# A change to a kernel

A Trainium2 kernel in Tile. Each change is traced through the code before it is run; then its result is given, and at the end why.

## The inputs

From the reference program:

~~~python
kernel_name = 'mk_adaln_d2_jaxref_r8_fb59f9'
~~~

The reference program's inputs, by name, type and shape:

~~~text
L0_attn_x: float32 [32, 256, 128]
L0_attn_w_dk: float32 [128, 128]
L0_attn_b_dk: float32 [128]
L0_attn_w_dv: float32 [128, 128]
L0_attn_b_dv: float32 [128]
L0_attn_w_uk: float32 [128, 128]
L0_attn_b_uk: float32 [128]
L0_attn_w_uv: float32 [128, 128]
L0_attn_b_uv: float32 [128]
L0_attn_w_o: float32 [128, 128]
L0_attn_b_o: float32 [128]
L0_ffn_gate_w: float32 [128, 8]
L0_ffn_w1: float32 [8, 128, 512]
L0_ffn_w2: float32 [8, 512, 128]
L0_ffn_w3: float32 [8, 128, 512]
L0_c: float32 [32, 128]
L0_wmod: float32 [128, 768]
L1_attn_in_proj_w: float32 [512, 128]
L1_attn_out_proj_w: float32 [128, 256]
L1_attn_conv_w_f: float32 [256, 4]
L1_attn_conv_b_f: float32 [256]
L1_attn_x_proj_w_f: float32 [40, 256]
L1_attn_dt_w_f: float32 [256, 8]
L1_attn_dt_b_f: float32 [256]
L1_attn_A_log_f: float32 [256, 16]
L1_attn_D_f: float32 [256]
L1_attn_conv_w_b: float32 [256, 4]
L1_attn_conv_b_b: float32 [256]
L1_attn_x_proj_w_b: float32 [40, 256]
L1_attn_dt_w_b: float32 [256, 8]
L1_attn_dt_b_b: float32 [256]
L1_attn_A_log_b: float32 [256, 16]
L1_attn_D_b: float32 [256]
L1_attn_ln1_g: float32 [128]
L1_attn_ln1_b: float32 [128]
L1_attn_ln_g: float32 [128]
L1_attn_ln_b: float32 [128]
L1_attn_kan_coef: float32 [2, 128, 128, 8]
L1_ffn_gate_w: float32 [128, 8]
L1_ffn_gate_b: float32 [8]
L1_ffn_w1: float32 [8, 128, 512]
L1_ffn_b1: float32 [8, 512]
L1_ffn_w2: float32 [8, 512, 128]
L1_ffn_b2: float32 [8, 128]
L1_c: float32 [32, 128]
L1_wmod: float32 [128, 768]
~~~

## The kernel

This version passes the check below. Parts that the changes do not touch are left out, as marked.

~~~python
# ... lines 1 to 3 stand in the diff
import concourse.bacc as bacc
import concourse.bass as bass
import concourse.tile as tile
from concourse import mybir
from concourse.bass_utils import run_bass_kernel_spmd
from concourse.masks import make_identity, make_upper_triangular
F32 = mybir.dt.float32
U32 = mybir.dt.uint32
AF = mybir.ActivationFunctionType
ALU = mybir.AluOpType
AX = mybir.AxisListType
PSUM = bass.MemoryType.PSUM
DRAM = bass.MemoryType.DRAM
P = 128
D = 128
T = 256
H = 16
DH = 8
HP = 32
E = 8
FF = 512
# ... lines 25 to 32 stand in the diff
DS = 16
DTR = 8
DC = 4
CG = P // DS
RG = 32
NQ = RG // CG
GRID = 8
MOD = 6 * D
SA, CA, GA, SB, CB, GB = range(6)
ROUND = 12582912.0
BIG = 1.0e30
MANUAL = {mybir.EngineType.PE, mybir.EngineType.Activation, mybir.EngineType.DVE, mybir.EngineType.Pool}
TURN = 6.283185
COLS = {}
for _name, _n in (
    ("b_dk", 1), ("b_dv", 1),
    ("conv_b", 2 * NB), ("D", 2 * NB), ("A_log", 2 * NB * DS),
    ("ln1_g", 1), ("ln1_b", 1), ("ln_g", 1), ("ln_b", 1), ("b1", E * NF),
):
    _at = sum(n for _, n in COLS.values())
    COLS[_name] = (_at, _n)
NCOLS = sum(n for _, n in COLS.values())
def body(ctx: ExitStack, tc: tile.TileContext, a: dict, out: bass.AP):
    nc = tc.nc
    n_b = a["x"].shape[0]
    n_t = n_b * T // P
    n_p = n_b // 2
    def pool(stack, name, bufs=1, space=None):
        return stack.enter_context(tc.tile_pool(name=name, bufs=bufs, **({"space": space} if space else {})))
    const = pool(ctx, "const")
    res = pool(ctx, "res")
    scratch = pool(ctx, "scratch", space=DRAM)
    ident = const.tile([P, P], F32, tag="ident", name="ident")
# ... lines 66 to 72 left out
    def col(name, i=0, n=1):
        at = COLS[name][0] + i
        return cols[:, at : at + n]
    iota_e = const.tile([P, E], F32, tag="iota_e", name="iota_e")
    nc.gpsimd.iota(iota_e[:], pattern=[[1, E]], base=0, channel_multiplier=0, allow_small_or_imprecise_dtypes=True)
    xs = []
# ... lines 79 to 83 left out
    mods = []
    with ExitStack() as st:
        mp = pool(st, "modp", 2)
        mps = pool(st, "modps", 2, PSUM)
        for layer in range(2):
# ... lines 89 to 94 left out
            mod = mp.tile([n_b, MOD], F32, tag="mod", name="mod")
            for half in range(2):
                ps = mps.tile([n_b, MOD // 2], F32, tag="ps", name="ps")
                cut = slice(half * MOD // 2, (half + 1) * MOD // 2)
                nc.tensor.matmul(ps[:], sc[:], wmod[:, cut], start=True, stop=True)
                nc.vector.tensor_copy(mod[:, cut], ps[:])
            for which in (CA, CB):
                cut = mod[:, which * D : (which + 1) * D]
                nc.vector.tensor_scalar(cut, cut, 1.0, None, ALU.add)
            for which in (GA, GB):
                cut = mod[:, which * D : (which + 1) * D]
# ... lines 106 to 109 left out
                nc.scalar.activation(size[:], cut, AF.Abs)
                nc.vector.tensor_scalar(size[:], size[:], 0.25, None, ALU.max)
                nc.vector.tensor_tensor(cut, sign[:], size[:], ALU.mult)
            mod_d = scratch.tile([n_b, MOD], F32, tag=f"mod{layer}", name=f"mod{layer}")
            nc.sync.dma_start(mod_d[:], mod[:])
            mods.append(mod_d)
    def norm(sp, to, src, eps, n=4):
        st6 = sp.tile([P, n, 6], F32, tag="st6", name="st6")
        mv = sp.tile([P, n, 2], F32, tag="mv", name="mv")
        for t in range(n):
            nc.vector.bn_stats(st6[:, t, :], src[:, t, :])
            nc.vector.bn_aggr(mv[:, t, :], st6[:, t, :])
        rstd = sp.tile([P, n], F32, tag="rstd", name="rstd")
        nc.vector.tensor_scalar(rstd[:], mv[:, :, 1], eps, None, ALU.add)
        nc.gpsimd.tensor_tensor(rstd[:], rstd[:], mhalf[:, :n], ALU.pow)
        for t in range(n):
            nc.vector.tensor_scalar(
                to[:, t, :], src[:, t, :], mv[:, t, 0:1], rstd[:, t : t + 1], ALU.subtract, ALU.mult
            )
    def per_row(mod, which, n):
        v = mod[:, :, which * D : (which + 1) * D]
        return v.unsqueeze(2).to_broadcast([P, n, 2, D])
    def tiles(t, n):
        return t.rearrange("p (b t) d -> p b t d", b=n)
# ... lines 134 to 139 stand in the diff
        sp = pool(st, "a_sp", 2)
        ap1 = pool(st, "a_1", 1)
        pp = pool(st, "a_p", 3)
        ps_s = pool(st, "a_pss", 3, PSUM)
        ps_m = pool(st, "a_psm", 2, PSUM)
        wdk, wdv, wuk, wuv, wo = (wa.tile([P, D], F32, tag=n, name=n) for n in ("wdk", "wdv", "wuk", "wuv", "wo"))
        for t, n in ((wdk, "w_dk"), (wdv, "w_dv"), (wuk, "w_uk"), (wuv, "w_uv"), (wo, "w_o")):
            nc.sync.dma_start(t[:], a[n])
        rows = wa.tile([P, 3, D], F32, tag="rows", name="rows")
        nc.sync.dma_start(rows[:].rearrange("p a d -> p (a d)"), a["rows"].partition_broadcast(P))
# ... lines 150 to 154 left out
        for i in range(2):
# ... lines 156 to 160 left out
            padded.append(three)
        cosB = cosT[:].unsqueeze(2).to_broadcast([P, 4, H, DH])
        half = DH // 2
# ... lines 164 to 174 left out
        def heads_transposed(to, pad, bb):
            ps = ps_s.tile([P, 2, 2 * T], F32, tag="s", name="s")
            for g in range(4):
                for t in range(2):
                    src = pad[:, 2 * bb + t, 4 * g : 4 * g + 4, :]
                    at = (g % 2) * T + t * P
                    nc.tensor.transpose(ps[:, g // 2, at : at + P], src.rearrange("p h d -> p (h d)"), ident[:])
            nc.scalar.copy(to[:].rearrange("p g t -> p (g t)"), ps[:].rearrange("p i t -> p (i t)"))
        def prepared(p):
            q_pad, k_pad, v_pad = padded[p % 2]
            mod = sp.tile([P, 2, 3 * D], F32, tag="mod", name="mod")
# ... lines 186 to 194 left out
            hT = sp.tile([P, 512], F32, tag="hT", name="hT")
# ... lines 196 to 199 left out
            for wd, wu, bias, row, which in ((wdk, wuk, "b_dk", 0, "k"), (wdv, wuv, "b_dv", 1, "v")):
# ... lines 201 to 212 left out
                if which == "k":
                    kk = ap1.tile([P, 4, D], F32, tag="kk", name="kk")
# ... lines 215 to 234 left out
        def maxima(b):
# ... lines 236 to 242 left out
            for g in range(4):
                for jp in range(2):
                    sc = unit(jp, g, qT, kT)
                    at = 4 * g + 2 * jp
# ... lines 247 to 258 left out
        def attended(b):
# ... lines 260 to 264 left out
            for g in range(4):
                exs = []
                for jp in range(2):
                    sc = unit(jp, g, kT, qmT)
                    ex = pp.tile([P, 2, 2, T], F32, tag="ex", name="ex")
# ... lines 270 to 284 left out
            for t in range(2):
# ... lines 286 to 291 left out
                nc.vector.tensor_tensor(
                    ao[:, t, :].rearrange("p (h d) -> p h d", d=DH),
                    by_head[:, :, 0:DH],
                    inv[:].unsqueeze(2).to_broadcast([P, H, DH]),
                    ALU.mult,
                )
            yield
            ps = ps_m.tile([P, 512], F32, tag="m", name="m")
            transposed(ps, ao, 2)
            aoT = sp.tile([P, T], F32, tag="aoT", name="aoT")
            nc.scalar.copy(aoT[:], ps[:, :T])
            ps = ps_m.tile([P, 512], F32, tag="m", name="m")
# ... lines 304 to 308 left out
            nc.vector.tensor_tensor(
                y[:],
                ps[:, : 2 * D].rearrange("p (t d) -> p t d", t=2),
                rows[:, 2, :].unsqueeze(1).to_broadcast([P, 2, D]),
                ALU.add,
            )
            ga = ready[b][:, bb, GA * D : (GA + 1) * D].unsqueeze(1).to_broadcast([P, 2, D])
# ... lines 316 to 583 stand in the diff
    with ExitStack() as st:
        wc = pool(st, "wc")
        sp = pool(st, "c_sp", 2)
        one = pool(st, "c_one", 1)
        big = pool(st, "c_big", 6)
        ps_a = pool(st, "c_psa", 1, PSUM)
        ps_u = pool(st, "c_psu", 2, PSUM)
        ps_y = pool(st, "c_psy", 1, PSUM)
        ps_m = pool(st, "c_psm", 1, PSUM)
        y_bank = ps_y.tile([P, 2, T], F32, tag="y", name="y")
        m_bank = ps_m.tile([P, 2, T], F32, tag="m", name="m")
        turns = iter(range(10**6))
# ... lines 596 to 600 left out
        nc.sync.dma_start(taps[:].rearrange("p d n c k -> p (d n c k)"), a["conv_rows"].partition_broadcast(P))
        for d in range(2):
            for n in range(NB):
                nc.gpsimd.tensor_tensor(
                    taps[:, d, n],
                    taps[:, d, n],
                    in_w[:, n * P : (n + 1) * P].unsqueeze(1).to_broadcast([P, DC, P]),
# ... lines 608 to 640 left out
            nc.vector.tensor_scalar(skip[:, i, :], ident[:], col("D", i), None, ALU.mult)
        das = []
        for d in range(2):
            das.append([wc.tile([P, 2, 2, T], F32, tag=f"da{d}{i}", name=f"da{d}{i}") for i in range(3)])
# ... lines 645 to 658 left out
        def vector_of(mod, i):
            return mod[:, i * D : (i + 1) * D].unsqueeze(1).to_broadcast([P, 2, D])
        def row_of(b):
            return xs[b // 2][:, 2 * (b % 2) : 2 * (b % 2) + 2, :]
        def normed(to, src, eps):
            st6 = sp.tile([P, 2, 6], F32, tag="st6", name="st6", bufs=3)
            mv = sp.tile([P, 2, 2], F32, tag="mv", name="mv", bufs=4)
# ... lines 666 to 669 left out
            yield
            rstd = sp.tile([P, 2], F32, tag="rstd", name="rstd", bufs=4)
            off = sp.tile([P, 2], F32, tag="off", name="off", bufs=4)
# ... lines 673 to 675 left out
            nc.gpsimd.tensor_scalar(off[:], off[:], -1.0, None, ALU.mult)
            yield
            for t in range(2):
                nc.scalar.activation(
                    to[:, t, :], src[:, t, :], AF.Identity, scale=rstd[:, t : t + 1], bias=off[:, t : t + 1]
                )
            yield
# ... lines 683 to 690 stand in the diff
            nc.gpsimd.tensor_tensor(h[:], h[:], vector_of(mod, CA), ALU.mult)
            nc.gpsimd.tensor_tensor(h[:], h[:], vector_of(mod, SA), ALU.add)
            yield
            o = one.tile([P, 2, D], F32, tag="o", name="o")
            yield from normed(o, h, 1e-12)
            ps = half_bank()
            transposed(ps, o, 2)
            oT = one.tile([P, T], F32, tag="oT", name="oT")
            nc.scalar.activation(oT[:], ps[:], AF.Identity, scale=col("ln1_g"), bias=col("ln1_b"))
            yield
            sz = sp.tile([P, NB, T], F32, tag="sz", name="sz", bufs=3)
            for n in range(NB):
                ps = half_bank()
                at = DI + n * P
                nc.tensor.matmul(ps[:], in_w[:, at : at + P], oT[:], start=True, stop=True)
                nc.scalar.copy(sz[:, n, :], ps[:])
            yield
            xc = sp.tile([P, 2, NB, T], F32, tag="xc", name="xc")
            for d in range(2):
                for n in range(NB):
                    ps = half_bank()
                    for c in range(DC - 1, -1, -1):
                        s = DC - 1 - c
                        to = ps[:, s:T] if d == 0 else ps[:, 0 : T - s]
                        of = oT[:, 0 : T - s] if d == 0 else oT[:, s:T]
# ... lines 716 to 723 left out
            bc = sp.tile([P, 2, 2, T], F32, tag="bc", name="bc")
            for d in range(2):
                for i in range(2):
                    ps = half_bank()
                    for n in range(NB):
                        nc.tensor.matmul(
# ... lines 730 to 734 left out
                            skip_group_check=True,
# ... lines 736 to 739 left out
            for d in range(2):
                ps = half_bank()
                for n in range(NB):
                    nc.tensor.matmul(
# ... lines 744 to 748 left out
                        skip_group_check=True,
                    )
                nc.scalar.copy(xd[0:DTR, d, :], ps[:DTR, :])
            yield
            dt = sp.tile([P, 2, NB, T], F32, tag="dt", name="dt")
            u = sp.tile([P, 2, NB, T], F32, tag="u", name="u")
            for d in range(2):
                for n in range(NB):
                    ps = half_bank()
                    nc.tensor.matmul(ps[:], dt_w[:, d, n * P : (n + 1) * P], xd[:, d, :], start=True, stop=True)
                    nc.scalar.activation(u[:, d, n, :], ps[:], AF.Abs)
                    nc.scalar.activation(dt[:, d, n, :], ps[:], AF.Relu)
                yield
            nc.scalar.activation(u[:], u[:], AF.Exp, scale=-1.0)
            nc.scalar.activation(u[:], u[:], AF.Ln, bias=1.0)
            yield
            nc.gpsimd.tensor_tensor(dt[:], dt[:], u[:], ALU.add)
# ... lines 766 to 772 stand in the diff
            nc.sync.dma_start(mod[:], mods[1][b, GA * D : (CB + 1) * D].partition_broadcast(P))
            ps = half_bank()
            for t in range(2):
                for i in range(2 * NB):
                    nc.tensor.matmul(
                        ps[:, t * D : (t + 1) * D],
# ... lines 779 to 782 left out
                        skip_group_check=True,
                    )
            om = one.tile([P, 2, D], F32, tag="om", name="om")
            nc.scalar.copy(om[:].rearrange("p t d -> p (t d)"), ps[:])
            yield
            yield from normed(om, om, 1e-12)
# ... lines 789 to 791 left out
            nc.scalar.activation(w[:], ps[:], AF.Identity, scale=turn[:, 0:1], bias=turn[:, 1:2])
            yield
            r = one.tile([P, GRID, T], F32, tag="r", name="r")
            m = one.tile([P, GRID, T], F32, tag="mag", name="mag")
            halves = [slice(i * GRID // 2, (i + 1) * GRID // 2) for i in range(2)]
# ... lines 797 to 811 left out
            for k in range(0, GRID, 2):
                ps = half_bank()
                for t in range(2):
                    for i in (k, k + 1):
                        for j, of in enumerate((m, r)):
                            nc.tensor.matmul(
# ... lines 818 to 822 left out
                                skip_group_check=True,
# ... lines 824 to 890 left out
        def scanned(k):
            e = live[k]
            step = 1 if e.d == 0 else -1
            e.hs = big.tile([P, 4, T], F32, tag="hs", name="hs")
# ... lines 895 to 906 left out
        def gathered(k):
# ... lines 908 to 910 left out
            if k % PER_Y == 0:
                nc.tensor.matmul(
# ... lines 913 to 917 left out
                    skip_group_check=True,
                )
            for i in range(4):
                for of in pair:
                    j, r, p, q = of.groups[i]
                    nc.tensor.matmul(
# ... lines 924 to 928 left out
                        skip_group_check=True,
# ... lines 930 to 932 left out
        def gate_y(i):
            b, at = divmod(i, 2 * NB)
# ... lines 935 to 938 left out
            if at == 2 * NB - 1:
                streams.append(back(b, ready.pop(b)[0], gated.pop(b)))
        with tc.manual_schedule(engines=MANUAL):
            started = 0
            for g in range(-3 - FRONT, n_u + 3 * UNITS):
                while started < n_b and g >= UNITS * started - 3 - FRONT:
                    streams.append(front(started))
# ... lines 946 to 956 left out
                    by_c(g)
                if g % 4 == 2 and 0 <= g - 6 < n_u:
                    gate_y((g - 6) // PER_Y)
                streams[:] = [s for s in streams if next(s, s) is not s]
                if g > n_u + 8 and not streams:
                    break
# ... lines 963 to 968 stand in the diff
        ps_h = pool(st, "d_psh", 2, PSUM)
        w1 = wd.tile([P, E, FF], F32, tag="w1", name="w1")
        nc.sync.dma_start(w1[:], a["w1_1"].rearrange("e d f -> d e f"))
        w2 = wd.tile([P, E, NF, D], F32, tag="w2", name="w2")
        nc.sync.dma_start(w2[:], a["w2_1"].rearrange("e (c f) d -> f e c d", f=P))
        b2 = wd.tile([P, E, D], F32, tag="b2", name="b2")
        nc.sync.dma_start(
            b2[:].rearrange("p e d -> p (e d)"), a["b2"].rearrange("e d -> (e d)").partition_broadcast(P)
        )
        gate_b = wd.tile([P, E], F32, tag="gate_b", name="gate_b")
        nc.sync.dma_start(gate_b[:], a["gate_b1"].partition_broadcast(P))
        iota_s = wd.tile([P, SLOTS], F32, tag="iota_s", name="iota_s")
        nc.gpsimd.iota(
            iota_s[:], pattern=[[1, SLOTS]], base=0, channel_multiplier=0, allow_small_or_imprecise_dtypes=True
        )
        pr = wide(rt)
        nc.vector.tensor_tensor(pr[:], lg[:], gate_b[:].unsqueeze(1).to_broadcast([P, n_t, E]), ALU.add)
        top = thin(rt)
        nc.vector.tensor_reduce(top[:], pr[:], AX.X, ALU.max)
        nc.vector.tensor_tensor(pr[:], pr[:], over_e(top[:], n_t), ALU.subtract)
        nc.scalar.activation(pr[:], pr[:], AF.Exp)
        tot = thin(rt)
        nc.vector.tensor_reduce(tot[:], pr[:], AX.X, ALU.add)
        nc.vector.reciprocal(tot[:], tot[:])
        nc.vector.tensor_tensor(pr[:], pr[:], over_e(tot[:], n_t), ALU.mult)
        gate, hot = first_max(rt, pr)
        run, _, ps = running(rt, ps_m, hot, n_t)
# ... lines 996 to 1053 left out
            ob = sp.tile([CAP, D], F32, tag="ob", name="ob")
# ... lines 1055 to 1059 left out
            gb = sp.tile([P, D], F32, tag="gb", name="gb")
# ... lines 1061 to 1064 left out
                got = sp.tile([P, D], F32, tag="got", name="got")
# ... lines 1066 to 1080 left out
    parts = {
        "b_dk": along(w("L0_attn_b_dk")),
        "b_dv": along(w("L0_attn_b_dv")),
        "ln1_g": along(w("L1_attn_ln1_g")),
        "ln1_b": along(w("L1_attn_ln1_b")),
        "ln_g": along(w("L1_attn_ln_g")),
# ... lines 1087 to 1090 left out
        parts[n] = along(*(w(f"L1_attn_{n}_{d}") for d in both))
# ... lines 1092 to 1165 left out
~~~

## The check

Each version is built for the chip and then run in the instruction-level simulator with its race detector on. The run must end, and the outputs must be finite and agree with the reference within bounds. A version can fail by a data race, a semaphore race, a deadlock, NaN or inf, wrong values, a read of memory that it has not written, or a refusal by the build. The simulator fills memory that was never written with NaN and refuses most reads of bytes that still belong to an earlier tile. Tile gives a tile its slot at its first write; tiles of one tag take their slots in the order in which the code first writes them, while other ready work may be reordered; a deadlock over slots is found when the kernel is built.

## Change 1, to the kernel above

~~~diff
--- before.py
+++ after.py
@@ -1,3 +1,4 @@
+import itertools
 import math
 from contextlib import ExitStack
 import numpy as np
@@ -25,8 +26,10 @@
 NF = FF // P
 CAP = 80
 SLOTS = E * CAP
-CH = 16
-BLOCKS = 2 * CH + E - 1
+CHUNKS = 7 * (4,) + (2, 2)
+BR = 2 * P
+WID = D + 4
+WBUF = 3
 ROW = 2 * FF + NF * D
 DI = 256
 NB = DI // P
@@ -134,6 +137,177 @@
     def transposed(ps, src, n):
         for t in range(n):
             nc.tensor.transpose(ps[:, t * P : (t + 1) * P], src[:, t, :], ident[:])
+    names, named = itertools.count(), ""
+    def over_e(v, n):
+        return v.unsqueeze(2).to_broadcast([P, n, E])
+    def restart(prefix):
+        nonlocal names, named
+        names, named = itertools.count(), prefix
+    def wide(pl, n=n_t):
+        k = f"{named}w{next(names)}"
+        return pl.tile([P, n, E], F32, tag=k, name=k)
+    def thin(pl, n=n_t):
+        k = f"{named}t{next(names)}"
+        return pl.tile([P, n], F32, tag=k, name=k)
+    def first_max(pl, v, n=n_t):
+        m = thin(pl, n)
+        nc.vector.tensor_reduce(m[:], v[:], AX.X, ALU.max)
+        eq = wide(pl, n)
+        nc.vector.tensor_tensor(eq[:], v[:], over_e(m[:], n), ALU.is_equal)
+        at = wide(pl, n)
+        nc.vector.tensor_scalar(at[:], eq[:], -float(E), float(E), ALU.mult, ALU.add)
+        nc.vector.tensor_tensor(at[:], at[:], iota_e[:].unsqueeze(1).to_broadcast([P, n, E]), ALU.add)
+        first = thin(pl, n)
+        nc.vector.tensor_reduce(first[:], at[:], AX.X, ALU.min)
+        nc.vector.tensor_tensor(eq[:], at[:], over_e(first[:], n), ALU.is_equal)
+        return m, eq
+    upper = const.tile([P, P], F32, tag="upper", name="upper")
+    make_upper_triangular(nc, upper[:])
+    ones = const.tile([P, P], F32, tag="ones", name="ones")
+    nc.gpsimd.memset(ones[:], 1.0)
+    def running(pl, ps_m, hot, n):
+        flat_hot = hot[:].rearrange("p t e -> p (t e)")
+        ps = ps_m.tile([P, 512], F32, tag="m", name="m")[:, : n * E]
+        nc.tensor.matmul(ps[:], ones[:], flat_hot, start=True, stop=True)
+        k = f"{named}{next(names)}"
+        tots = pl.tile([P, E, n], F32, tag=f"tots{k}", name=f"tots{k}")
+        nc.vector.tensor_copy(tots[:], ps[:].rearrange("p (t e) -> p e t", e=E))
+        cont = pl.tile([P, E, n], F32, tag=f"cont{k}", name=f"cont{k}")
+        nc.gpsimd.memset(cont[:], 1.0)
+        nc.gpsimd.memset(cont[:, :, 0:1], 0.0)
+        so_far = pl.tile([P, E, n], F32, tag=f"sofar{k}", name=f"sofar{k}")
+        nc.vector.tensor_tensor_scan(
+            so_far[:].rearrange("p e t -> p (e t)"),
+            cont[:].rearrange("p e t -> p (e t)"),
+            tots[:].rearrange("p e t -> p (e t)"),
+            0.0,
+            ALU.mult,
+            ALU.add,
+        )
+        nc.vector.tensor_tensor(tots[:], so_far[:], tots[:], ALU.subtract)
+        ps = ps_m.tile([P, 512], F32, tag="m", name="m")[:, : n * E]
+        nc.tensor.matmul(ps[:], upper[:], flat_hot, start=True, stop=True)
+        return tots, so_far, ps
+    n_tok = n_b * T
+    n_blocks = 2 * n_tok // BR + E - 1
+    layer0 = ctx.enter_context(ExitStack())
+    rc = pool(layer0, "r_const")
+    rh = pool(layer0, "r_h")
+    rt = pool(layer0, "r_t")
+    rs = pool(layer0, "r_s", 2)
+    gate0 = rc.tile([P, E], F32, tag="gate0", name="gate0")
+    nc.sync.dma_start(gate0[:], a["gate_w0"])
+    room = E * n_tok
+    rows_in = scratch.tile([room + BR, WID], F32, tag="rows_in", name="rows_in")
+    rows_out = scratch.tile([2 * n_tok, D], F32, tag="rows_out", name="rows_out")
+    FILL = 16
+    blank = rc.tile([P, FILL, WID], F32, tag="blank", name="blank")
+    nc.gpsimd.memset(blank[:], 0.0)
+    nc.gpsimd.memset(blank[:, :, D : D + 1], float(4 * n_tok))
+    def blanked(part, parts):
+        n = room // P // FILL // parts
+        flat = rows_in[0:room, :].rearrange("(p a k) w -> p a (k w)", p=P, k=FILL)
+        nc.scalar.dma_start(
+            flat[:, part * n : (part + 1) * n, :],
+            blank[:].rearrange("p k w -> p (k w)").unsqueeze(1).to_broadcast([P, n, FILL * WID]),
+        )
+        if part == 0:
+            nc.scalar.dma_start(rows_in[room:, :].rearrange("(p k) w -> p k w", k=2), blank[:, 0:2, :])
+    ids = rc.tile([P, n_t], F32, tag="ids", name="ids")
+    nc.gpsimd.iota(ids[:], pattern=[[P, n_t]], base=0, channel_multiplier=1, allow_small_or_imprecise_dtypes=True)
+    ids2 = rc.tile([P, n_t], F32, tag="ids2", name="ids2")
+    nc.gpsimd.tensor_scalar(ids2[:], ids[:], float(n_tok), None, ALU.add)
+    filled = rc.tile([P, E], F32, tag="filled", name="filled")
+    nc.gpsimd.iota(
+        filled[:], pattern=[[n_tok, E]], base=-1, channel_multiplier=0, allow_small_or_imprecise_dtypes=True
+    )
+    def routed(first, n_rows, ps_m):
+        n = 2 * n_rows
+        k = f"{n}_"
+        hs = [rh.tile([P, n, WID], F32, tag=f"h{i}_{n}", name=f"h{i}_{n}") for i in range(2)]
+        lg = rt.tile([P, n, E], F32, tag=k + "lg", name="lg")
+        for i in range(n // 4):
+            p = first // 2 + i
+            mod = rs.tile([P, 2, 2 * D], F32, tag="mod", name="mod")
+            for j in range(2):
+                nc.sync.dma_start(mod[:, j, :], mods[0][2 * p + j, SB * D : (CB + 1) * D].partition_broadcast(P))
+            h = hs[0][:, 4 * i : 4 * i + 4, 0:D]
+            norm(rs, h, xs[p], 1e-5)
+            yield
+            nc.gpsimd.tensor_tensor(tiles(h, 2), tiles(h, 2), per_row(mod, CB - SB, 2), ALU.mult)
+            nc.gpsimd.tensor_tensor(tiles(h, 2), tiles(h, 2), per_row(mod, 0, 2), ALU.add)
+            yield
+            ps = ps_m.tile([P, 512], F32, tag="m", name="m")
+            transposed(ps, h, 4)
+            hT = rs.tile([P, 512], F32, tag="hT", name="hT")
+            nc.scalar.copy(hT[:], ps[:])
+            nc.scalar.copy(hs[1][:, 4 * i : 4 * i + 4, 0:D], h)
+            yield
+            ps = ps_m.tile([P, 512], F32, tag="m", name="m")
+            for t in range(4):
+                nc.tensor.matmul(
+                    ps[:, t * E : (t + 1) * E], hT[:, t * P : (t + 1) * P], gate0[:], start=True, stop=True
+                )
+            nc.vector.tensor_copy(lg[:, 4 * i : 4 * i + 4, :].rearrange("p t e -> p (t e)"), ps[:, : 4 * E])
+            yield
+        restart(k)
+        mag = wide(rt, n)
+        nc.scalar.activation(mag[:], lg[:], AF.Abs)
+        def multiplier(to, m, base):
+            far = wide(rt, n)
+            nc.vector.tensor_tensor(far[:], mag[:], over_e(m[:], n), ALU.max)
+            diff = wide(rt, n)
+            nc.vector.tensor_tensor(diff[:], lg[:], over_e(m[:], n), ALU.subtract)
+            nc.vector.scalar_tensor_tensor(far[:], far[:], 0.02, diff[:], ALU.mult, ALU.add)
+            nc.vector.tensor_scalar(far[:], far[:], 0.0, None, ALU.is_ge)
+            ex = wide(rt, n)
+            nc.vector.tensor_tensor(ex[:], base[:], over_e(m[:], n), ALU.subtract)
+            nc.scalar.activation(ex[:], ex[:], AF.Exp)
+            nc.vector.tensor_tensor(ex[:], ex[:], far[:], ALU.mult)
+            tot = thin(rt, n)
+            nc.vector.tensor_reduce(tot[:], ex[:], AX.X, ALU.add)
+            nc.vector.reciprocal(to, tot[:])
+        of_t = slice(2 * first, 2 * first + n)
+        for to, of in zip(hs, (ids, ids2)):
+            nc.gpsimd.tensor_copy(to[:, :, D], of[:, of_t])
+        m1, hot1 = first_max(rt, lg, n)
+        yield
+        multiplier(hs[0][:, :, D + 1], m1, lg)
+        yield
+        rest = wide(rt, n)
+        nc.vector.tensor_scalar(rest[:], hot1[:], -BIG, None, ALU.mult)
+        nc.vector.tensor_tensor(rest[:], rest[:], lg[:], ALU.add)
+        m2, hot2 = first_max(rt, rest, n)
+        yield
+        multiplier(hs[1][:, :, D + 1], m2, rest)
+        yield
+        hot = wide(rt, n)
+        nc.vector.tensor_tensor(hot[:], hot1[:], hot2[:], ALU.add)
+        before, so_far, within = running(rt, ps_m, hot, n)
+        nc.vector.tensor_tensor(before[:], before[:], filled[:].unsqueeze(2).to_broadcast([P, E, n]), ALU.add)
+        nc.vector.tensor_tensor(filled[:], filled[:], so_far[:, :, n - 1], ALU.add)
+        at = wide(rt, n)
+        nc.vector.tensor_tensor(
+            at[:], before[:].rearrange("p e t -> p t e"), within.rearrange("p (t e) -> p t e", e=E), ALU.add
+        )
+        rows_at = []
+        for i, hot_i in enumerate((hot1, hot2)):
+            nc.vector.tensor_tensor(hot_i[:], hot_i[:], at[:], ALU.mult)
+            row = thin(rt, n)
+            nc.vector.tensor_reduce(row[:], hot_i[:], AX.X, ALU.add)
+            row_u = rt.tile([P, n], U32, tag=f"{k}row{i}", name=f"{k}row{i}")
+            nc.vector.tensor_copy(row_u[:], row[:])
+            rows_at.append(row_u)
+        yield
+        for t in range(n):
+            for row_u, h in zip(rows_at, hs):
+                nc.gpsimd.indirect_dma_start(
+                    out=rows_in[:],
+                    out_offset=bass.IndirectOffsetOnAxis(ap=row_u[:, t : t + 1], axis=0),
+                    in_=h[:, t, :],
+                    in_offset=None,
+                )
+            yield
     with ExitStack() as st:
         wa = pool(st, "wa")
         pads = pool(st, "pads")
@@ -316,268 +490,143 @@
             nc.gpsimd.tensor_tensor(y[:], y[:], ga, ALU.mult)
             nc.gpsimd.tensor_tensor(x, x, y[:], ALU.add)
         ready, scored = {}, {}
+        behind = []
         def together(*work):
             work = [w for w in work if w is not None]
             while work:
                 work = [w for w in work if next(w, work) is not work]
+                if behind and next(behind[0], behind) is behind:
+                    behind.pop(0)
         together(prepared(0))
         ahead = None
         together(maxima(0))
+        starts = list(itertools.accumulate(CHUNKS, initial=0))
         for b in range(n_b):
+            if b in starts[1:]:
+                behind.append(routed(b - CHUNKS[starts.index(b) - 1], CHUNKS[starts.index(b) - 1], ps_m))
+            if b in range(1, 5):
+                blanked(b - 1, 4)
             p, bb = divmod(b, 2)
             if bb == 0:
                 ahead = prepared(p + 1) if p + 1 < n_p else None
             together(attended(b), maxima(b + 1) if b + 1 < n_b else None, ahead if bb == 0 else None)
-    names = iter(range(1000))
-    def over_e(v, n):
-        return v.unsqueeze(2).to_broadcast([P, n, E])
-    def wide(pl, n=n_t):
-        k = f"w{next(names)}"
-        return pl.tile([P, n, E], F32, tag=k, name=k)
-    def thin(pl, n=n_t):
-        k = f"t{next(names)}"
-        return pl.tile([P, n], F32, tag=k, name=k)
-    def first_max(pl, v, n=n_t):
-        m = thin(pl, n)
-        nc.vector.tensor_reduce(m[:], v[:], AX.X, ALU.max)
-        eq = wide(pl, n)
-        nc.vector.tensor_tensor(eq[:], v[:], over_e(m[:], n), ALU.is_equal)
-        at = wide(pl, n)
-        nc.vector.tensor_scalar(at[:], eq[:], -float(E), float(E), ALU.mult, ALU.add)
-        nc.vector.tensor_tensor(at[:], at[:], iota_e[:].unsqueeze(1).to_broadcast([P, n, E]), ALU.add)
-        first = thin(pl, n)
-        nc.vector.tensor_reduce(first[:], at[:], AX.X, ALU.min)
-        nc.vector.tensor_tensor(eq[:], at[:], over_e(first[:], n), ALU.is_equal)
-        return m, eq
-    upper = const.tile([P, P], F32, tag="upper", name="upper")
-    make_upper_triangular(nc, upper[:])
-    ones = const.tile([P, P], F32, tag="ones", name="ones")
-    nc.gpsimd.memset(ones[:], 1.0)
-    def running(pl, ps_m, hot, n):
-        flat_hot = hot[:].rearrange("p t e -> p (t e)")
-        ps = ps_m.tile([P, 512], F32, tag="m", name="m")[:, : n * E]
-        nc.tensor.matmul(ps[:], ones[:], flat_hot, start=True, stop=True)
-        k = next(names)
-        tots = pl.tile([P, E, n], F32, tag=f"tots{k}", name=f"tots{k}")
-        nc.vector.tensor_copy(tots[:], ps[:].rearrange("p (t e) -> p e t", e=E))
-        cont = pl.tile([P, E, n], F32, tag=f"cont{k}", name=f"cont{k}")
-        nc.gpsimd.memset(cont[:], 1.0)
-        nc.gpsimd.memset(cont[:, :, 0:1], 0.0)
-        so_far = pl.tile([P, E, n], F32, tag=f"sofar{k}", name=f"sofar{k}")
-        nc.vector.tensor_tensor_scan(
-            so_far[:].rearrange("p e t -> p (e t)"),
-            cont[:].rearrange("p e t -> p (e t)"),
-            tots[:].rearrange("p e t -> p (e t)"),
-            0.0,
-            ALU.mult,
-            ALU.add,
-        )
-        nc.vector.tensor_tensor(tots[:], so_far[:], tots[:], ALU.subtract)
-        ps = ps_m.tile([P, 512], F32, tag="m", name="m")[:, : n * E]
-        nc.tensor.matmul(ps[:], upper[:], flat_hot, start=True, stop=True)
-        return tots, so_far, ps
-    n_c = n_t // CH
+        while behind:
+            together(behind.pop(0))
     with ExitStack() as st:
-        wb = pool(st, "wb")
-        sp = pool(st, "b_sp", 2)
-        hp = pool(st, "b_h", 2 * CH // 4)
-        lgp = pool(st, "b_lg", 2)
-        rt = pool(st, "b_rt")
-        actp = pool(st, "b_act", 3)
-        gp = pool(st, "b_got", 4)
+        bc = pool(st, "b_c")
+        bp = pool(st, "b_bp", 3)
+        op = pool(st, "b_op", 4)
         ps_m = pool(st, "b_psm", 2, PSUM)
         ps_h = pool(st, "b_psh", 2, PSUM)
         ps_o = pool(st, "b_pso", 2, PSUM)
-        gate0 = wb.tile([P, E], F32, tag="gate0", name="gate0")
-        nc.sync.dma_start(gate0[:], a["gate_w0"])
-        iota_p = wb.tile([P, 1], F32, tag="iota_p", name="iota_p")
+        iota_p = bc.tile([P, 1], F32, tag="iota_p", name="iota_p")
         nc.gpsimd.iota(iota_p[:], pattern=[[0, 1]], base=0, channel_multiplier=1, allow_small_or_imprecise_dtypes=True)
-        iota_k = wb.tile([P, BLOCKS], F32, tag="iota_k", name="iota_k")
+        iota_k = bc.tile([P, n_blocks], F32, tag="iota_k", name="iota_k")
         nc.gpsimd.iota(
-            iota_k[:], pattern=[[1, BLOCKS]], base=0, channel_multiplier=0, allow_small_or_imprecise_dtypes=True
+            iota_k[:], pattern=[[1, n_blocks]], base=0, channel_multiplier=0, allow_small_or_imprecise_dtypes=True
         )
-        zeros = wb.tile([P, D], F32, tag="zeros", name="zeros")
-        nc.gpsimd.memset(zeros[:], 0.0)
-        rows_in, rows_out = [], []
-        for k in range(n_c):
-            t = scratch.tile([BLOCKS * P, D], F32, tag=f"in{k}", name=f"in{k}")
-            nc.sync.dma_start(
-                t[:].rearrange("(k p) d -> p k d", p=P), zeros[:].unsqueeze(1).to_broadcast([P, BLOCKS, D])
+        empty = bc.tile([P, E], F32, tag="empty", name="empty")
+        nc.gpsimd.iota(
+            empty[:], pattern=[[n_tok, E]], base=-1, channel_multiplier=0, allow_small_or_imprecise_dtypes=True
+        )
+        for _ in routed(starts[-2], CHUNKS[-1], ps_m):
+            pass
+        restart("k")
+        blocks = thin(bc, E)
+        nc.vector.tensor_tensor(blocks[:], filled[:], empty[:], ALU.subtract)
+        nc.vector.tensor_scalar(blocks[:], blocks[:], 1.0 / BR, 0.5 - 0.5 / BR, ALU.mult, ALU.add)
+        nc.vector.tensor_scalar(blocks[:], blocks[:], ROUND, None, ALU.add)
+        nc.vector.tensor_scalar(blocks[:], blocks[:], -ROUND, None, ALU.add)
+        upto = thin(bc, E)
+        nc.vector.tensor_tensor_scan(upto[:], ones[:, :E], blocks[:], 0.0, ALU.mult, ALU.add)
+        past = wide(bc, n_blocks)
+        nc.vector.tensor_tensor(
+            past[:],
+            iota_k[:].unsqueeze(2).to_broadcast([P, n_blocks, E]),
+            upto[:].unsqueeze(1).to_broadcast([P, n_blocks, E]),
+            ALU.is_ge,
+        )
+        of = thin(bc, n_blocks)
+        nc.vector.tensor_reduce(of[:], past[:], AX.X, ALU.add)
+        nc.vector.tensor_tensor(past[:], past[:], blocks[:].unsqueeze(1).to_broadcast([P, n_blocks, E]), ALU.mult)
+        at = thin(bc, n_blocks)
+        nc.vector.tensor_reduce(at[:], past[:], AX.X, ALU.add)
+        nc.vector.tensor_tensor(at[:], iota_k[:], at[:], ALU.subtract)
+        nc.vector.tensor_scalar(at[:], at[:], float(P), None, ALU.mult)
+        nc.vector.scalar_tensor_tensor(at[:], of[:], float(n_tok // 2), at[:], ALU.mult, ALU.add)
+        nc.vector.tensor_scalar(at[:], at[:], float(room // 2), iota_p[:], ALU.min, ALU.add)
+        at_u = bc.tile([P, n_blocks], U32, tag="at_u", name="at_u")
+        nc.vector.tensor_copy(at_u[:], at[:])
+        nc.vector.tensor_scalar(of[:], of[:], float(E - 1), float(P), ALU.min, ALU.mult)
+        w_at = thin(bc, n_blocks)
+        nc.vector.tensor_scalar(w_at[:], of[:], iota_p[:], None, ALU.add)
+        same = thin(bc, n_blocks)
+        nc.vector.tensor_tensor(same[:, WBUF:], of[:, WBUF:], of[:, : n_blocks - WBUF], ALU.is_equal)
+        nc.vector.scalar_tensor_tensor(
+            w_at[:, WBUF:], same[:, WBUF:], float(2 * E * P), w_at[:, WBUF:], ALU.mult, ALU.add
+        )
+        w_u = bc.tile([P, n_blocks], U32, tag="w_u", name="w_u")
+        nc.vector.tensor_copy(w_u[:], w_at[:])
+        ws = [bc.tile([P, ROW], F32, tag=f"w{i}", name=f"w{i}") for i in range(WBUF)]
+        two_rows = rows_in[:].rearrange("(r k) w -> r (k w)", k=2)
+        for j in range(n_blocks):
+            w = ws[j % WBUF]
+            nc.gpsimd.indirect_dma_start(
+                out=w[:],
+                out_offset=None,
+                in_=a["moe0"],
+                in_offset=bass.IndirectOffsetOnAxis(ap=w_u[:, j : j + 1], axis=0),
+                bounds_check=E * P - 1,
+                oob_is_err=False,
             )
-            rows_in.append(t)
-            rows_out.append(scratch.tile([BLOCKS * P, D], F32, tag=f"out{k}", name=f"out{k}"))
-        def routed(k):
-            lg = lgp.tile([P, CH, E], F32, tag="lg", name="lg")
-            hs = []
-            for i in range(CH // 4):
-                p = k * CH // 4 + i
-                mod = sp.tile([P, 2, 2 * D], F32, tag="mod", name="mod")
-                for j in range(2):
-                    nc.sync.dma_start(
-                        mod[:, j, :], mods[0][2 * p + j, SB * D : (CB + 1) * D].partition_broadcast(P)
+            h = bp.tile([P, 2, WID], F32, tag="h", name="h", bufs=5)
+            nc.gpsimd.indirect_dma_start(
+                out=h[:].rearrange("p t w -> p (t w)"),
+                out_offset=None,
+                in_=two_rows,
+                in_offset=bass.IndirectOffsetOnAxis(ap=at_u[:, j : j + 1], axis=0),
+            )
+            to_u = bp.tile([P, 2], U32, tag="to_u", name="to_u", bufs=5)
+            nc.vector.tensor_copy(to_u[:], h[:, :, D])
+            ps = ps_m.tile([P, 512], F32, tag="m", name="m")
+            for t in range(2):
+                nc.tensor.transpose(ps[:, t * P : (t + 1) * P], h[:, t, 0:D], ident[:])
+            hT = bp.tile([P, BR], F32, tag="hT", name="hT")
+            nc.vector.tensor_copy(hT[:], ps[:, :BR])
+            g = bp.tile([P, NF, BR], F32, tag="g", name="g")
+            for half in range(2):
+                cut = slice(half * NF // 2, (half + 1) * NF // 2)
+                pa = ps_h.tile([P, NF // 2, BR], F32, tag="pa", name="pa")
+                pb = ps_h.tile([P, NF // 2, BR], F32, tag="pb", name="pb")
+                for i, to in enumerate((pa, pb)):
+                    for c in range(NF // 2):
+                        f = i * FF + (cut.start + c) * P
+                        nc.tensor.matmul(to[:, c, :], w[:, f : f + P], hT[:], start=True, stop=True)
+                nc.scalar.activation(g[:, cut, :], pa[:], AF.Silu)
+                nc.vector.tensor_tensor(g[:, cut, :], g[:, cut, :], pb[:], ALU.mult)
+            po = ps_o.tile([P, 512], F32, tag="po", name="po")
+            o = op.tile([P, 2, D], F32, tag="o", name="o")
+            for t in range(2):
+                for c in range(NF):
+                    f = 2 * FF + c * D
+                    nc.tensor.matmul(
+                        po[:, t * D : (t + 1) * D],
+                        g[:, c, t * P : (t + 1) * P],
+                        w[:, f : f + D],
+                        start=(c == 0),
+                        stop=(c == NF - 1),
+                        skip_group_check=True,
                     )
-                h = hp.tile([P, 4, D], F32, tag="h", name="h")
-                norm(sp, h, xs[p], 1e-5)
-                nc.gpsimd.tensor_tensor(tiles(h, 2), tiles(h, 2), per_row(mod, CB - SB, 2), ALU.mult)
-                nc.gpsimd.tensor_tensor(tiles(h, 2), tiles(h, 2), per_row(mod, 0, 2), ALU.add)
-                hs.append(h)
-                ps = ps_m.tile([P, 512], F32, tag="m", name="m")
-                transposed(ps, h, 4)
-                hT = sp.tile([P, 512], F32, tag="hT", name="hT")
-                nc.scalar.copy(hT[:], ps[:])
-                ps = ps_m.tile([P, 512], F32, tag="m", name="m")
-                for t in range(4):
-                    nc.tensor.matmul(
-                        ps[:, t * E : (t + 1) * E], hT[:, t * P : (t + 1) * P], gate0[:], start=True, stop=True
-                    )
-                nc.vector.tensor_copy(lg[:, 4 * i : 4 * i + 4, :].rearrange("p t e -> p (t e)"), ps[:, : 4 * E])
-            mag = wide(rt, CH)
-            nc.scalar.activation(mag[:], lg[:], AF.Abs)
-            def multiplier(m, base):
-                far = wide(rt, CH)
-                nc.vector.tensor_tensor(far[:], mag[:], over_e(m[:], CH), ALU.max)
-                diff = wide(rt, CH)
-                nc.vector.tensor_tensor(diff[:], lg[:], over_e(m[:], CH), ALU.subtract)
-                nc.vector.scalar_tensor_tensor(far[:], far[:], 0.02, diff[:], ALU.mult, ALU.add)
-                nc.vector.tensor_scalar(far[:], far[:], 0.0, None, ALU.is_ge)
-                ex = wide(rt, CH)
-                nc.vector.tensor_tensor(ex[:], base[:], over_e(m[:], CH), ALU.subtract)
-                nc.scalar.activation(ex[:], ex[:], AF.Exp)
-                nc.vector.tensor_tensor(ex[:], ex[:], far[:], ALU.mult)
-                tot = thin(rt, CH)
-                nc.vector.tensor_reduce(tot[:], ex[:], AX.X, ALU.add)
-                nc.vector.reciprocal(tot[:], tot[:])
-                return tot
-            m1, hot1 = first_max(rt, lg, CH)
-            mult1 = multiplier(m1, lg)
-            rest = wide(rt, CH)
-            nc.vector.tensor_scalar(rest[:], hot1[:], -BIG, None, ALU.mult)
-            nc.vector.tensor_tensor(rest[:], rest[:], lg[:], ALU.add)
-            m2, hot2 = first_max(rt, rest, CH)
-            mult2 = multiplier(m2, rest)
-            hot = wide(rt, CH)
-            nc.vector.tensor_tensor(hot[:], hot1[:], hot2[:], ALU.add)
-            before, so_far, within = running(rt, ps_m, hot, CH)
-            blocks = thin(rt, E)
-            nc.vector.tensor_scalar(
-                blocks[:], so_far[:, :, CH - 1], 1.0 / P, 0.5 - 0.5 / P, ALU.mult, ALU.add
-            )
-            nc.vector.tensor_scalar(blocks[:], blocks[:], ROUND, None, ALU.add)
-            nc.vector.tensor_scalar(blocks[:], blocks[:], -ROUND, None, ALU.add)
-            upto = thin(rt, E)
-            nc.vector.tensor_tensor_scan(upto[:], ones[:, :E], blocks[:], 0.0, ALU.mult, ALU.add)
-            nc.vector.tensor_tensor(blocks[:], upto[:], blocks[:], ALU.subtract)
-            nc.vector.tensor_scalar(blocks[:], blocks[:], float(P), -1.0, ALU.mult, ALU.add)
-            nc.vector.tensor_tensor(
-                before[:], before[:], blocks[:].unsqueeze(2).to_broadcast([P, E, CH]), ALU.add
-            )
-            at = wide(rt, CH)
-            nc.vector.tensor_tensor(
-                at[:], before[:].rearrange("p e t -> p t e"), within.rearrange("p (t e) -> p t e", e=E), ALU.add
-            )
-            rows_at = []
-            for hot_i in (hot1, hot2):
-                nc.vector.tensor_tensor(hot_i[:], hot_i[:], at[:], ALU.mult)
-                row = thin(rt, CH)
-                nc.vector.tensor_reduce(row[:], hot_i[:], AX.X, ALU.add)
-                kk = f"row{next(names)}"
-                row_u = rt.tile([P, CH], U32, tag=kk, name=kk)
-                nc.vector.tensor_copy(row_u[:], row[:])
-                rows_at.append(row_u)
-            kk = f"past{next(names)}"
-            past = rt.tile([P, BLOCKS, E], F32, tag=kk, name=kk)
-            nc.vector.tensor_tensor(
-                past[:],
-                iota_k[:].unsqueeze(2).to_broadcast([P, BLOCKS, E]),
-                upto[:].unsqueeze(1).to_broadcast([P, BLOCKS, E]),
-                ALU.is_ge,
-            )
-            of = thin(rt, BLOCKS)
-            nc.vector.tensor_reduce(of[:], past[:], AX.X, ALU.add)
-            nc.vector.tensor_scalar(of[:], of[:], float(E - 1), float(P), ALU.min, ALU.mult)
-            nc.vector.tensor_scalar(of[:], of[:], iota_p[:], None, ALU.add)
-            kk = f"of{next(names)}"
-            of_u = rt.tile([P, BLOCKS], U32, tag=kk, name=kk)
-            nc.vector.tensor_copy(of_u[:], of[:])
-            for t in range(CH):
-                for row_u in rows_at:
-                    nc.gpsimd.indirect_dma_start(
-                        out=rows_in[k][:],
-                        out_offset=bass.IndirectOffsetOnAxis(ap=row_u[:, t : t + 1], axis=0),
-                        in_=hs[t // 4][:, t % 4, :],
-                        in_offset=None,
-                    )
-            return rows_at, (mult1, mult2), of_u
-        def experts(k, of_u):
-            for j in range(BLOCKS):
-                w = actp.tile([P, ROW], F32, tag="w", name="w")
+                nc.scalar.activation(o[:, t, :], po[:, t * D : (t + 1) * D], AF.Copy, scale=h[:, t, D + 1 : D + 2])
                 nc.gpsimd.indirect_dma_start(
-                    out=w[:],
-                    out_offset=None,
-                    in_=a["moe0"],
-                    in_offset=bass.IndirectOffsetOnAxis(ap=of_u[:, j : j + 1], axis=0),
-                )
-                h = actp.tile([P, D], F32, tag="hb", name="hb", bufs=4)
-                nc.sync.dma_start(h[:], rows_in[k][j * P : (j + 1) * P, :])
-                ps = ps_m.tile([P, 512], F32, tag="m", name="m")
-                nc.tensor.transpose(ps[:, :P], h[:], ident[:])
-                hT = actp.tile([P, P], F32, tag="hbT", name="hbT")
-                nc.vector.tensor_copy(hT[:], ps[:, :P])
-                pa = ps_h.tile([P, NF, P], F32, tag="pa", name="pa")
-                pb = ps_h.tile([P, NF, P], F32, tag="pb", name="pb")
-                for i, to in enumerate((pa, pb)):
-                    for c in range(NF):
-                        at = i * FF + c * P
-                        nc.tensor.matmul(to[:, c, :], w[:, at : at + P], hT[:], start=True, stop=True)
-                s = actp.tile([P, NF, P], F32, tag="s", name="s")
-                nc.scalar.activation(s[:], pa[:], AF.Silu)
-                g = actp.tile([P, NF, P], F32, tag="g", name="g")
-                nc.vector.tensor_tensor(g[:], s[:], pb[:], ALU.mult)
-                po = ps_o.tile([P, 512], F32, tag="po", name="po")
-                for c in range(NF):
-                    at = 2 * FF + c * D
-                    nc.tensor.matmul(po[:, :D], g[:, c, :], w[:, at : at + D], start=(c == 0), stop=(c == NF - 1))
-                o = actp.tile([P, D], F32, tag="ob", name="ob")
-                nc.scalar.copy(o[:], po[:, :D])
-                nc.sync.dma_start(rows_out[k][j * P : (j + 1) * P, :], o[:])
-        def combined(k, rows_at, mults):
-            for i in range(CH // 4):
-                p = k * CH // 4 + i
-                mod = sp.tile([P, 2, D], F32, tag="gb", name="gb")
-                for j in range(2):
-                    nc.sync.dma_start(
-                        mod[:, j, :], mods[0][2 * p + j, GB * D : (GB + 1) * D].partition_broadcast(P)
-                    )
-                acc = sp.tile([P, 4, D], F32, tag="acc", name="acc")
-                for t in range(4):
-                    at = slice(4 * i + t, 4 * i + t + 1)
-                    for c in range(2):
-                        got = gp.tile([P, D], F32, tag="got", name="got")
-                        nc.gpsimd.indirect_dma_start(
-                            out=got[:],
-                            out_offset=None,
-                            in_=rows_out[k][:],
-                            in_offset=bass.IndirectOffsetOnAxis(ap=rows_at[c][:, at], axis=0),
-                        )
-                        if c == 0:
-                            nc.vector.tensor_scalar(acc[:, t, :], got[:], mults[c][:, at], None, ALU.mult)
-                        else:
-                            nc.vector.scalar_tensor_tensor(
-                                acc[:, t, :], got[:], mults[c][:, at], acc[:, t, :], ALU.mult, ALU.add
-                            )
-                nc.vector.tensor_tensor(tiles(acc, 2), tiles(acc, 2), per_row(mod, 0, 2), ALU.mult)
-                nc.vector.tensor_tensor(xs[p][:], xs[p][:], acc[:], ALU.add)
-        ahead = routed(0)
-        done = None
-        for k in range(n_c):
-            rows_at, mults, of_u = ahead
-            if k + 1 < n_c:
-                ahead = routed(k + 1)
-            experts(k, of_u)
-            if done is not None:
-                combined(*done)
-            done = k, rows_at, mults
-        combined(*done)
+                    out=rows_out[:],
+                    out_offset=bass.IndirectOffsetOnAxis(ap=to_u[:, t : t + 1], axis=0),
+                    in_=o[:, t, :],
+                    in_offset=None,
+                    bounds_check=2 * n_tok - 1,
+                    oob_is_err=False,
+                )
+    layer0.close()
     h2_d = [scratch.tile([P, 2, D], F32, tag=f"h2_{b}", name=f"h2_{b}") for b in range(n_b)]
     route = pool(ctx, "route")
     lg = route.tile([P, n_t, E], F32, tag="lg1", name="lg1")
@@ -683,8 +732,20 @@
         ready = {}
         def front(b):
             x = row_of(b)
+            of_two = sp.tile([P, 2, 2, D], F32, tag="of_two", name="of_two")
+            for i in range(2):
+                nc.sync.dma_start(
+                    of_two[:, i], rows_out[i * n_tok + b * T : i * n_tok + (b + 1) * T, :].rearrange("(t p) d -> p t d", p=P)
+                )
+            gb = sp.tile([P, D], F32, tag="gb0", name="gb0")
+            nc.sync.dma_start(gb[:], mods[0][b, GB * D : (GB + 1) * D].partition_broadcast(P))
             mod = sp.tile([P, 2 * D], F32, tag="mod_a", name="mod_a")
             nc.sync.dma_start(mod[:], mods[1][b, 0 : 2 * D].partition_broadcast(P))
+            yield
+            nc.gpsimd.tensor_tensor(of_two[:, 0], of_two[:, 0], of_two[:, 1], ALU.add)
+            nc.gpsimd.tensor_tensor(of_two[:, 0], of_two[:, 0], vector_of(gb, 0), ALU.mult)
+            yield
+            nc.gpsimd.tensor_tensor(x, x, of_two[:, 0], ALU.add)
             yield
             h = sp.tile([P, 2, D], F32, tag="h", name="h", bufs=4)
             yield from normed(h, x, 1e-5)
@@ -766,7 +827,7 @@
             yield
             nc.gpsimd.tensor_tensor(u[:], dt[:], xc[:], ALU.mult)
             ready[b] = h, sz, xc, dt, u, bc
-        FRONT = 23
+        FRONT = 25
         def back(b, h, ys):
             x = row_of(b)
             mod = sp.tile([P, 3 * D], F32, tag="mod_b", name="mod_b")
@@ -963,6 +1024,7 @@
     with ExitStack() as st:
         wd = pool(st, "wd")
         rt = pool(st, "d_rt")
+        restart("d")
         sp = pool(st, "d_sp", 4)
         ps_m = pool(st, "d_psm", 2, PSUM)
         ps_d = pool(st, "d_psd", 1, PSUM)
~~~

### Trace

1. The diff, in order.
- Imports `itertools`. Constants: `CHUNKS` (seven 4s, two 2s, sum 32), `BR` = 256, `WID` = D + 4 = 132, `WBUF` = 3.
- Helpers (`wide`, `thin`, `first_max`, `running`) move up, with `named` as tag prefix. New pools `r_const`, `r_h`, `r_t`, `r_s`; DRAM tiles `rows_in` and `rows_out`; tile `blank`; generator `routed`.
- Phase A: list `behind`, stepped inside `together`; `blanked` at b = 1 to 4.
- Phase B: one pass over `n_blocks` blocks, three fixed weight tiles `ws`, gathers of two rows per partition, scatters into `rows_out`; `combined` goes.
- `front` adds the layer 0 result; `FRONT` 23 to 25; `restart("d")`.

2. Sizes. `CHUNKS` and the old `n_c = n_t // CH` agree with n_b = 32. Then n_tok = 8192, n_t = 64, room = 65536, `rows_in` has 65792 rows of 132, and n_blocks = 64 + 7 = 71. In `blanked`, n = 65536 // 128 // 16 // 4 = 8, and the view has 32 entries of `a`, so parts 0 to 3 cover 0:32. Part 0 also writes the 256 tail rows. Every row of `rows_in` is blanked before any scatter: at b = 4 `routed` is only appended, and its first step comes inside `together`, after `blanked(3, 4)`.

3. Chunk timing. Does `routed` read `xs` early? `starts` is 0, 4, ..., 28, 30, 32. At b = 4 it is `routed(0, 4)`, after `together` finished rows 0 to 3. At b = 16 it is `routed(12, 4)`. At b = 30 it is `routed(28, 2)`, and the call after the loop is `routed(30, 2)`. Each token is routed once.

4. Tag numbering. `restart(k)` resets shared counters after the logits are made. `together` steps only `behind[0]`, so two generators do not interleave their names while b runs. `while behind: together(behind.pop(0))` could step two together if two were left. The yields of `attended` and `maxima` are partly left out, so how many remain is not shown; this stays a possibility only. Prefixes "8_" and "4_" keep the two shapes apart.

5. Row addresses. `filled` starts at e * 8192 - 1, and the inclusive triangular count starts at 1, so expert 0's first row is 0 and expert 7's is 57344. After a chunk `filled` gains `so_far[:, :, n - 1]`, the chunk total per expert. At most 8192 rows per expert fit its region.

6. Blocks. `filled - empty` is the count c. The rounding gives 0 for c = 0 (0.498), 1 for c = 1 (0.502), 1 for 256 (1.498), 2 for 257 (1.502). The sum of the ceilings is at most 71. `at` is 4096 * expert + 128 * local block, clipped to 32768, plus p; its maximum 32895 is the last of 32896 pairs. A surplus block reads the blank tail. In bounds.

7. Weights. At j = 0, 1, 2 all indices are at most 1023 and `ws[0..2]` are filled. At j = 3, if expert(3) equals expert(0), 2048 is added, `bounds_check=E * P - 1` drops the transfer, and `ws[0]` still holds that expert. A dropped load repeats one already there, also through a chain such as j = 6. `same[:, :WBUF]` is never written, and only `same[:, WBUF:]` is read. This closes.

8. Output scatter. A real row's id lies in 0 to 16383; a blank row carries 32768 and is dropped by `bounds_check=2 * n_tok - 1`. Each token writes id and id + 8192 once, so `rows_out` is wholly written before `front` reads it. `scale=h[:, t, D + 1 : D + 2]` supplies the reciprocal that `combined` used to apply.

9. PSUM in phase B. `pa` and `pb` are 2 * 256 * 4 = 2048 bytes, one bank each: four banks with two slots. `ps_m` and `ps_o` add two each, eight in all. In `po` the group of t = 0 ends before t = 1 starts in the same bank. The Trainium skill's page on PSUM says a first matmul clears written-bits, not data, across the bank; the finished t = 0 columns are kept. This holds.

10. Columns of the packed row. Who writes all 132 columns of `hs` before the scatter? The tiles are `rh.tile([P, n, WID], ...)`. Writers:
- `hs[0]`: `norm` and two gpsimd operations into `0:D`.
- `hs[1]`: `nc.scalar.copy(hs[1][:, 4 * i : 4 * i + 4, 0:D], h)`.
- Both: `nc.gpsimd.tensor_copy(to[:, :, D], of[:, of_t])`, column 128.
- Both: `multiplier(hs[..][:, :, D + 1], ...)`, ending in `nc.vector.reciprocal(to, tot[:])`, column 129.

Columns 130 and 131 have no writer. `routed` is printed whole, and no memset of `hs` stands in it. `blank` is zeroed over all 132 columns, but it is another tile and fills DRAM, not these SBUF bytes.

11. The reader is `in_=h[:, t, :]` in the `indirect_dma_start` into `rows_in[:]`. For t = 0 of the first chunk it takes bytes 0 to 527 of each partition's entry. Bytes 520 to 527 were never written through this tile. The scatter copies them over the zeros that `blanked` put in columns 130 and 131. This happens for all 8 values of t and both tiles.

12. Does something make that read harmless? Downstream only `h[:, t, 0:D]`, column D and column D + 1 are used, so the stray words reach no arithmetic and no output. The values would be right. The read itself remains: a DMA that names the bytes as its source. `r_h` is opened after the `modp` pool has closed, so its bytes can be fresh (NaN) or a former tile's. From the second chunk on, `h0_8` and `h1_8` with one slot are new tiles over the earlier ones, and again nothing writes those columns. The check lists a read of unwritten memory as a failure by itself.

13. `front`. `of_two[:, i]` takes 256 rows of `rows_out` as [P, 2, D]; `gb` is [P, D] and `vector_of(gb, 0)` broadcasts it. The gpsimd operands are all SBUF. One yield became three, and `FRONT` rose by two, so `ready[b]` is set at the same g as before. The growth is 2 * 2048 + 2 * 512 = 5 KiB in a pool whose total is not printed.

14. Weighing. The addresses, block map, weight reuse and dropped rows all close. What stands is step 10: two of the 132 columns of each `hs` tile are read by the first scatter and never written. It is met on every schedule, at the first scatter of `routed(0, 4)`, before phase B. The interleaving of step 4 is later and only possible. The forecast is a refused read of unwritten or formerly owned bytes. The remaining doubt is whether the simulator lets a plain copy carry them, since nothing computes with them.

Verdict before the run: it reads memory that it has not written, or goes out of bounds (chance of passing: 23 in 100).

### Result

The version read memory that it had not written, or went out of bounds.

~~~text
RuntimeError: Attempt to read data for sbuf tensor h0_8_1416 (id: 177) accessed memory that's potentially conflicting with
  - mod_120 (line 98, 
~~~

## Trying a fix

Steps 10 to 12 found it: the refused read of `h0_8_1416` is the scatter's `in_=h[:, t, :]` over columns 130 and 131. The former owner `mod_120` matches the closed `modp` pool; the message is cut after it. The repair tried here writes both columns of both `hs` tiles.

~~~diff
--- before.py
+++ after.py
@@ -226,4 +226,6 @@
         k = f"{n}_"
         hs = [rh.tile([P, n, WID], F32, tag=f"h{i}_{n}", name=f"h{i}_{n}") for i in range(2)]
+        for h in hs:
+            nc.gpsimd.memset(h[:, :, D + 2 : WID], 0.0)
         lg = rt.tile([P, n, E], F32, tag=k + "lg", name="lg")
         for i in range(n // 4):
~~~

The memsets give columns 130 and 131 a writer in every chunk, so each scatter reads 132 owned columns. No space is added. They become the first write of each `hs` tile, so a later chunk waits there for the scatters of the chunk before, which stand earlier in the code; no circular wait follows. What remains is a fault in phase B or `front` that this early stop hid. Chance of passing: 82 in 100.

The patched version passed the check.

The run confirms that the scatter's source is now written in all 132 columns; the patched version was not run on a chip. The patch cures the fault and keeps the 132-column row, at the price of two more Pool instructions per chunk. One clause of the forecast is too wide: "a later chunk waits there for the scatters of the chunk before". The first chunk of two rows writes `h0_4` and `h1_4`, other tags than `h0_8`.

## Why change 1 failed

The check as stated gives the rule: most reads of bytes that still belong to an earlier tile are refused, whether or not anything computes with them. Before the change, `h` was `[P, 4, D]` and `norm` wrote all D columns that the scatter read. On a chip (not run) the stray words would only be copied to DRAM and back, so by the code only the checker objects.

The trace in hindsight. Step 10 decided it, by listing the writers of each column, and step 11 by naming the reader. Recounted: 132 columns, bytes 520 to 527, 71 blocks, pairs up to 32895, 5 KiB of growth, two yields added against `FRONT` 25; these agree. The first result settles the doubt closing step 14: a plain copy of such bytes is refused. It also bears out step 12's guess that `r_h` might lie over a former tile's bytes. Step 4 rested on left-out yields of `attended` and `maxima`; the patched version keeps that code unchanged, and it passed.

To carry over. When a change packs extra fields into a row and moves whole rows by DMA, count the columns that have a writer against the row's width; spare padding is read too, even when no later code uses it.
